# A change to a kernel

A Trainium2 kernel in raw Bass. Each change is traced through the code before it is run; then its result is given, and at the end why.

## The inputs

From the reference program:

~~~python
kernel_name = 'mk_gps_d1_gnn_r8_b8b90d'
~~~

The reference program's inputs, by name, type and shape:

~~~text
x: float32 [6250, 256]
src: int32 [206250]
dst: int32 [206250]
edge_weight: float32 [206250]
L0_gnn_W6: float32 [256, 256]
L0_gnn_b6: float32 [256]
L0_gnn_W7: float32 [256, 256]
L0_gnn_b7: float32 [256]
L0_gnn_Wp: float32 [256, 256]
L0_gnn_bp: float32 [256]
L0_mix_wq: float32 [256, 256]
L0_mix_wk: float32 [256, 256]
L0_mix_wv: float32 [256, 256]
L0_mix_wo: float32 [256, 256]
L0_mix_bo: float32 [256]
L0_mix_ln_k_g: float32 [64]
L0_mix_ln_k_b: float32 [64]
L0_mix_ln_v_g: float32 [64]
L0_mix_ln_v_b: float32 [64]
L0_ffn_Wr: float32 [256, 8]
L0_ffn_br: float32 [8]
L0_ffn_W1: float32 [8, 256, 512]
L0_ffn_b1: float32 [8, 512]
L0_ffn_W2: float32 [8, 512, 256]
L0_ffn_b2: float32 [8, 256]
L0_ffn_gamma: float32 [256]
L0_ffn_beta: float32 [256]
~~~

## The kernel

This version passes the check below. Parts that the changes do not touch are left out, as marked.

~~~python
import concourse.bass as bass
from concourse import mybir
from contextlib import ExitStack
N = 6250
D = 256
E = 206250
NE = 8
F = 512
CAPACITY = 977.0
P = 128
W = 32
QT = 4
R = 125
NT = N // R
HI = -(-N // P)
AW = max(HI * P, N + W)
TR = -(-E // P)
ND = 18
KT = 30
GR = 6
GT = GR * QT
NG = -(-(TR - KT * ND) // GT)
NQ = NG * GR
NR = NG * QT
# ... lines 25 to 35 stand in the diff
PD = 13
RT = 7
HR = NT * RT
ZB = 96
ZX = 64
# ... lines 41 to 43 left out
RQ = 6
TW = 258
# ... lines 46 to 48 left out
CHUNKS = [(c, min(4, NT - c)) for c in range(0, NT, 4)]
NC = len(CHUNKS)
# ... lines 51 to 59 left out
RF = 3
FIRST = 6
# ... lines 62 to 68 stand in the diff
HK = R + 2 * NT
XC = D + 1
AP_ = NT * P
PW = AP_ // PA
BATCHES = [(t, min(DB, T - t)) for t in range(0, T, DB)]
def size_of(d):
    return KT if d < ND else GT
def tile_of(d):
# ... lines 77 to 98 stand in the diff
    if _j < NG:
        ORDER.append(("g", _j))
FIRST_TILE = {}
_t = 0
# ... lines 103 to 106 left out
for _x in range(NX):
    FIRST_TILE["c", ND + _x] = FIRST_TILE["g", GX[_x]]
for _g in range(NG):
    for _j in range(QT):
        FIRST_TILE["r", QT * _g + _j] = FIRST_TILE["g", _g] + GR * _j
# ... lines 112 to 117 stand in the diff
LO_MAX = {u: LO_MIN[u] + 2 * SL for u in PARTS}
ORIGIN = {u: max(LO_MIN[u], 0) // CR * CR for u in PARTS}
ADD_AT = [{min((p + 1) * GR + TURN, NQS[L] + 1): p for p in range(len(SG[L]))} for L in range(2)]
LAST = max(*ADD_AT[0], *FIN_AT[0], *ADD_AT[1], *FIN_AT[1])
ADDED = []
# ... lines 123 to 130 left out
ADD_NO = [{u: k for k, (_, u) in enumerate(order)} for order in ADDED]
ADD_STEP = [{u: s for s, u in order} for order in ADDED]
NU = [len(order) for order in ADDED]
# ... lines 134 to 137 left out
    return sum(1 for at, _ in ADDED[0] if at < s)
def ready_step(L, rows):
    return 1 + max(ADD_STEP[L][u] for u in PARTS_OF[L] if LO_MIN[u] < rows)
def hidden_steps():
    at, s = {}, 0
    for i in range(NT):
# ... lines 144 to 146 left out
        at[s] = i
        s += 1
    return at
# ... lines 150 to 156 stand in the diff
def chunk_segments(n):
    return (["scl", "hid0", "relu0", "hid1", "relu1"] + [f"{k}{t}" for t in range(0, n, 2) for k in ("out", "add")]
            + ["stat", "aggr", "inv", "norm", "tr0", "cp0", "tr1", "cp1"])
def stream_steps():
    plan = []
    for c in range(NC - 2):
        at = ready_step(1, (CHUNKS[c][0] + CHUNKS[c][1]) * R)
# ... lines 164 to 166 left out
    at = ready_step(1, (CHUNKS[NC - 2][0] + CHUNKS[NC - 2][1]) * R)
    plan += [(at, [seg]) for seg in a[:4]]
    a = a[4:]
    at = ready_step(1, N)
# ... lines 171 to 173 left out
    for at, segs in plan:
# ... lines 175 to 182 left out
for _u in PARTS:
    _low = min(LO_MAX[_u] + (W if _u[0] == "r" else P), N) - CR
    assert LO_MAX[_u] + P - ORIGIN[_u] <= CR + SP_
    assert _u not in ADD_STEP[0] or all(_freed[i] < ADD_STEP[0][_u] for i in range(NT) if i * R < _low), _u
    _late = [c for c in range(NC) if CHUNKS[c][0] * R < _low]
    assert _u not in ADD_STEP[1] or all(_freed1[c] < ADD_STEP[1][_u] for c in _late), _u
fp32 = mybir.dt.float32
i32 = mybir.dt.int32
# ... lines 191 to 197 stand in the diff
    rows = [[f(u) for u in PARTS] for f in (LO_MIN.get, LO_MAX.get, ORIGIN.get)]
    return rows[0] + rows[1] + rows[2] + [
        W - 0.5, 0.5, 0.5, 0.5, 0.5, RT - 0.5, 0.5, RT - 0.5, P - RT + 0.5, 0.5 - (ZB - RT), 0.5, -1e-4, 0.0, -1e-20,
        1e15, 0.5 - (ZX - RT)]
def gnn_block(nc, srcT, srcR, dstT, dstR, dstO, wO, wT, x, W6, b6, W7, b7, Wp, bp, wkvT, woT, wq, bo, lng, lnb,
              Wr, br, W1, b1, W2, b2, gamma, beta, need, out):
    ctx = ExitStack()
    with ctx:
        def sb(name, shape, dt=fp32):
            return ctx.enter_context(nc.sbuf_tensor(name, shape, dt))
        def dram(name, shape, dt=fp32):
            return nc.dram_tensor(name, shape, dt, kind="Internal").ap()
# ... lines 210 to 213 left out
        xtd = dram("xtd", [NC, P, 2 * 4 * R])
        x2d = dram("x2d", [N, D])
        x2nd = dram("x2nd", [N, D])
        x2t = dram("x2t", [NC, P, 2 * 4 * R])
# ... lines 218 to 224 stand in the diff
        srcf = src[:, :].bitcast(fp32)
        rel = sb("rel", [P, TA])
        wn = sb("wn", [P, TA])
        accb = sb("accb", [P, 3 * (CR + SP_)])
# ... lines 229 to 231 left out
        X = xb[:, :].rearrange("p (t c) -> p t c", c=XC)
        ab = sb("ab", [P, 2 * AP_ + 8])
        A = [ab[0:R, k * AP_:(k + 1) * AP_].rearrange("p (h c) -> p h c", c=P) for k in range(2)]
        A1 = [ab[0:R, k * AP_ + 1:(k + 1) * AP_ + 1].rearrange("p (h c) -> p h c", c=P) for k in range(2)]
# ... lines 236 to 243 left out
        agd = sb("agd", [P, XC])
        mlb = sb("mlb", [P, 2 * MLS * (HR + R)])
# ... lines 246 to 263 stand in the diff
        lnp = sb("lnp", [P, 4 * D])
        LNG, LNB_ = lnp[:, 0:2 * D], lnp[:, 2 * D:4 * D]
        bo_b, bp_b, BOP = lnp[:, 0:D], lnp[:, D:2 * D], lnp[:, 2 * D:3 * D]
        kvb = sb("kvb", [P, 2056])
# ... lines 268 to 274 left out
        h8 = sb("h8", [P, 4, 8])
        st = sb("st", [P, 2, LNB, 6])
        mv = sb("mv", [P, 2, LNB, 2])
        rs = sb("rs", [P, 2, LNB])
# ... lines 279 to 286 stand in the diff
        Sf = Sb[:, :, :, :].rearrange("p s j c -> p (s j c)")
# ... lines 288 to 290 left out
        sv = Sf[0:1, 104:120]
# ... lines 292 to 346 left out
        F2 = ring(ab, 2 * 8 * 4 * R, RF)
# ... lines 348 to 354 stand in the diff
            return ap[i * R:(i + 1) * R, 0:D]
        def blocks(ap):
# ... lines 357 to 363 stand in the diff
        s_hh, s_hl, s_wa, s_wp, s_dm = (sem(k) for k in ("s_hh", "s_hl", "s_wa", "s_wp", "s_dm"))
        s_nv, s_nsq, s_nx = (sem(k) for k in ("s_nv", "s_nsq", "s_nx"))
        s_qb, s_rel = sem("s_qb"), sem("s_rel")
        s_dcp, s_dsum, s_rsd, s_flag = (sem(k) for k in ("s_dcp", "s_dsum", "s_rsd", "s_flag"))
        s_g = [sem(f"s_g{i}") for i in range(RQ)]
        s_eq, s_S, s_mm, s_cp, s_tr, s_add, s_dad, s_pass = (
            sem(k) for k in ("s_eq", "s_S", "s_mm", "s_cp", "s_tr", "s_add", "s_dad", "s_pass"))
        s_xs, s_M, s_L, s_az, s_bld, s_ev, s_c0, s_r0, s_mul, s_lc, s_tc = (
            sem(k) for k in ("s_xs", "s_M", "s_L", "s_az", "s_bld", "s_ev", "s_c0", "s_r0", "s_mul", "s_lc", "s_tc"))
        l_as = [sem("l_as0"), sem("l_as1")]
# ... lines 374 to 378 left out
        l_xr, l_w2, l_rdi, l_rb = (sem(k) for k in ("l_xr", "l_w2", "l_rdi", "l_rb"))
        l_ap = [sem(f"l_ap{k}") for k in range(5)]
# ... lines 381 to 398 left out
        def loads_of(n, parity):
            return (n + 1 - parity) // 2
        def kv_copied(s):
            return min(max((s - FIRST) // 5 + 1, 0), NT)
# ... lines 403 to 411 stand in the diff
            return (1, 0) if c == NC - 1 else (0, c)
        def order_of(c, seg):
            kind = [c_ for s in sorted(STREAM_AT) for c_, k in STREAM_AT[s] if k == seg]
            return kind.index(c) + 1
        def stats_until(c):
# ... lines 417 to 430 stand in the diff
                self.e, self.value = e, {}
                self.regs = [[e.alloc_register(f"{name}{k}_{j}") for j in range(4)] for k in range(2)]
            def load(self, group):
                d, q = group
                regs, n = self.regs[(3 * d + q if d < ND else 3 * ND + 2 * (d - ND) + q) % 2], min(4, size_of(d) // 3 - 4 * q)
                self.e.reg_load(regs[0:n], tbt[0:1, d * TK + 4 * q:d * TK + 4 * q + n])
                for j in range(n):
                    self.value[tile_of(d) + TK * q + 3 * j] = self.e.snap(regs[j], min_val=0, max_val=(1 << 3 * TB) - 1)
            def of(self, t):
                j = chunk_of(t)[1] % 3
                v = self.value[t - j]
                if j:
                    v = v >> TB * j
                if j < 2:
                    v = v & ((1 << TB) - 1)
                return v.with_bounds(min_val=0, max_val=P - RT)
        def pe_program(e):
# ... lines 448 to 496 left out
            def hidden(i, s, slowly):
                c0 = base_col(i * R)
# ... lines 499 to 507 left out
                for h in range(2):
                    lhs = accs[:, h, i * R:(i + 1) * R] if slowly else acc[:, h, c0:c0 + R]
                    ins = e.matmul(PS[4][0:R, D:2 * D], lhs, w6[:, h, :], start=h == 0, stop=h == 1)
                ins.then_inc(s_hmm, 1)
            def turn(L, g):
                e.wait_ge(s_cp, L * NG + g + 1)
                bank = PS[g % 2]
# ... lines 515 to 519 left out
            def mm(L, j):
                qi, slot, wd = L * NQ + j, j % RQ, (XC if L == 0 else D)
# ... lines 522 to 524 left out
                if r == 0 and g >= 2:
                    done = ADD_NO[L]["r", QT * SG[L][g - 2] + QT - 1] + 1
                    e.wait_ge(s_add, L * NU[0] + done)
                    if L == 0:
                        e.wait_ge(s_dad, done)
                for k in range(QT):
                    ins = e.matmul(PS[g % 2][k * W:(k + 1) * W, 0:wd], Sb[:, qi % NS, k, :], msg[:, slot * QT + k, 0:wd],
# ... lines 532 to 545 stand in the diff
                if k == 0:
                    if L == 0:
                        e.wait_ge(s_ev, tile_of(d + 1))
                        e.wait_ge(s_r0, r0_before(tile_of(d + 1)))
                        e.wait_ge(s_xs, NT)
                    else:
                        e.wait_ge(l_xr, 16 * 5)
# ... lines 553 to 568 stand in the diff
                for h in range(2):
# ... lines 570 to 576 stand in the diff
                for t in b[:1]:
                    build(t)
                if s in FIN_AT[L]:
                    dense_turn(L, FIN_AT[L][s])
# ... lines 581 to 614 left out
            e.wait_ge(l_wts, 16 * N_WTS)
            e.wait_ge(s_flag, 1)
            flag = e.value_load(flg[0:1, 0:1], min_val=0, max_val=1)
# ... lines 618 to 624 stand in the diff
                    if s in HID_AT:
                        hidden(HID_AT[s], s, True)
            with e.Else():
                for s in range(STEPS0):
                    sums(0, s)
                    kv(s)
# ... lines 631 to 637 stand in the diff
            ins.then_inc(s_mp, 1)
# ... lines 639 to 645 left out
            def stream(c, seg, slowly):
                (i0, n), k = CHUNKS[c], c % 2
                j, ci = half(c)
                wd, c0 = n * R, base_col(i0 * R)
# ... lines 650 to 684 left out
            with e.If(flag != 0):
                slow_sums(1)
# ... lines 687 to 694 stand in the diff
                        stream(c, seg, True)
            with e.Else():
                for s in range(STEPS1):
                    sums(1, s)
                    for c, seg in STREAM_AT.get(s, ()):
                        if c == NC - 1 and seg == "hid0":
                            e.wait_ge(s_add, NU[0] + NU[1])
# ... lines 702 to 709 left out
            def up(c):
                wd = CHUNKS[c][1] * R
# ... lines 712 to 744 left out
        def dve_program(e):
# ... lines 746 to 934 left out
            e.tensor_scalar(fl[0:R, 3:4], fl[0:R, 3:4], -1.0, None, ALU.mult).then_inc(s_st, 1)
# ... lines 936 to 939 left out
            e.wait_ge(s_st, 20)
            e.wait_ge(s_dsum, 2)
            e.tensor_reduce(sv[0:1, 10:14], PS[3][0:1, :].rearrange("p (k m) -> p k m", m=P), AX.X, ALU.max).then_inc(s_st, 1)
            e.tensor_reduce(sv[0:1, 14:15], PS[4][0:1, 0:P], AX.X, ALU.max).then_inc(s_st, 1)
            e.memset(accb[:, :], 0.0).then_inc(s_hz, 1)
            e.wait_ge(s_st, 22)
            e.tensor_scalar(sv[0:1, 11:12], sv[0:1, 11:12], sv[0:1, 13:14], -1.0, ALU.mult, ALU.mult).then_inc(s_st, 1)
# ... lines 947 to 955 stand in the diff
            e.wait_ge(s_flag, 1)
            flag = e.value_load(flg[0:1, 0:1], min_val=0, max_val=1)
            def kv(s):
                i, ph = divmod(s - FIRST, 5)
# ... lines 960 to 963 left out
                if ph == 2:
                    e.wait_ge(s_kmm, i + 1)
                    e.tensor_reduce(h8[0:R, 0, :], ps3, AX.X, ALU.add).then_inc(s_kv, 1)
# ... lines 967 to 1000 left out
            def hidden(i, slowly):
# ... lines 1002 to 1013 left out
                c0 = base_col(i * R)
# ... lines 1015 to 1018 left out
            tile_columns = TileColumns(e, "dt")
            def load_columns(kind, table, n, width, m):
# ... lines 1021 to 1024 left out
                for j in range(m):
                    regs[kind, "at", n + j] = e.snap(regs[kind, j], min_val=0, max_val=width)
            def load_next(L, s):
                if s + 1 in ADD_AT[L]:
# ... lines 1029 to 1037 stand in the diff
                    e.wait_ge(s_mm, qi - NS + 1)
                e.tensor_tensor(Sb[:, qi % NS, :, :], iof[:, 0:W].unsqueeze(1).to_broadcast([P, QT, W]),
                                rel[:, column(L, j):column(L, j) + QT].unsqueeze(2).to_broadcast([P, QT, W]),
                                ALU.is_equal).then_inc(s_eq, 1)
# ... lines 1042 to 1058 left out
            def add(L, g):
                bank = PS[g % 2]
                for j in range(QT):
                    b = regs["run", "at", QT * SG[L][g] + j]
                    settled_window()
                    e.wait_ge(s_tr, L * NG + g + 1)
                    o = acc[:, :, bass.ds(b, W)]
                    e.tensor_tensor(o, o, bank[:, 0:2 * P].rearrange("p (h c) -> p h c", h=2)[:, :, j * W:(j + 1) * W],
                                    ALU.add).then_inc(s_add, 1)
                    if L == 0:
# ... lines 1069 to 1071 left out
                        e.tensor_tensor(o, o, bank[0:1, 2 * P + j * W:2 * P + (j + 1) * W], ALU.add).then_inc(s_dad, 1)
                    added[0] += 1
            def add_chunk(L, d):
                b = regs["chunk", "at", CH[L][d]]
# ... lines 1076 to 1082 stand in the diff
                        e.wait_ge(s_dad, added[0])
                    o = degr[:, bass.ds(b, P)]
# ... lines 1085 to 1091 stand in the diff
                    e.wait_ge(s_bld, builds_before(s - 1))
                n, o, c0 = len(b), s % 2 * MLS, TS + b[0]
                e.tensor_tensor(Mb[:, o:o + n, :], iof[:, 0:HR].unsqueeze(1).to_broadcast([P, n, HR]),
                                rel[:, c0:c0 + n].unsqueeze(2).to_broadcast([P, n, HR]), ALU.is_equal).then_inc(s_M, 1)
# ... lines 1096 to 1101 stand in the diff
                    e.wait_ge(l_as[d % 2], 16 * PA * loads_of(d - 1, d % 2))
                e.memset(A[d % 2][:, :, (ZB if d < ND else ZX):P], 0.0).then_inc(s_az, 1)
            def first_column(t):
# ... lines 1105 to 1116 stand in the diff
                e.wait_ge(w_v, 1)
                e.sem_clear(w_v)
            def slow_tile(L, col, rows):
                settle(e.tensor_copy(slow[:, 0:1], rel[:, bass.ds(col, 1)]))
# ... lines 1121 to 1146 left out
            def slow_sums(L):
# ... lines 1148 to 1168 left out
                for g0, n in SPANS[L]:
                    with e.Fori(0, n) as g:
                        for s in range(RQ):
                            e.wait_ge(s_g[s], g * 64 + 64 * (1 + rounds + L * NG))
                            for j in range(QT):
                                slow_tile(L, g * GT + (GT * g0 + s * QT + j), msg[:, s * QT + j, :])
                            e.sem_inc(s_mm, 1)
                    rounds += n
                def single_rows(t0, n):
                    with e.Fori(0, n) as t:
                        e.sem_inc(w_rf, 1)
# ... lines 1180 to 1182 left out
                for t0, n in SINGLE[L]:
# ... lines 1184 to 1190 stand in the diff
                        hidden(HID_AT[s - 1], True)
                    kv(s)
            with e.Else():
# ... lines 1194 to 1199 left out
                for s in range(STEPS0):
# ... lines 1201 to 1203 left out
                    if s in HID_AT and HID_AT[s] and HID_AT[s] % 8 == 0:
# ... lines 1205 to 1213 stand in the diff
                        add(0, ADD_AT[0][s])
# ... lines 1215 to 1217 left out
                    load_next(0, s)
# ... lines 1219 to 1232 stand in the diff
                (i0, n), k = CHUNKS[c], c % 2
                j, ci = half(c)
                wd, c0 = n * R, base_col(i0 * R)
                B_out = PS[1 if j else 6]
                if seg == "scl" and slowly:
                    e.wait_ge(l_rb, 16 * (c + 1))
                    e.sem_inc(c_scl, 1)
# ... lines 1240 to 1287 left out
            with e.If(flag != 0):
                slow_sums(1)
                e.tensor_copy(slow[:, 9:10], iof[:, 0:1]).then_inc(s_pass, 1)
# ... lines 1291 to 1293 left out
            with e.Else():
# ... lines 1295 to 1298 left out
                for s in range(STEPS1):
                    if s + 2 < NQS[1]:
                        equal(1, s + 2)
# ... lines 1302 to 1307 stand in the diff
                        stream(c, seg, False)
                    load_next(1, s)
                e.tensor_copy(slow[:, 9:10], iof[:, 0:1]).then_inc(s_pass, 1)
# ... lines 1311 to 1405 left out
        def act_program(e):
# ... lines 1407 to 1465 left out
            def lift(L, g):
                wd = XC if L == 0 else D
                e.wait_ge(s_mm, L * NQ + GR * (g + 1))
                if L * NG + g >= 1:
                    e.wait_ge(s_tr, L * NG + g)
                e.activation(ag[:, 0:wd], PS[g % 2][:, 0:wd], ACT.Copy).then_inc(s_cp, 1)
            def lift_chunk(L, d):
                wd = XC if L == 0 else D
# ... lines 1474 to 1480 stand in the diff
                b = tile_columns.of(t)
# ... lines 1482 to 1496 stand in the diff
                        e.wait_ge(l_t1, 16 * NB)
                        e.wait_ge(s_rsd, 3)
                    e.activation(X[0:R, t, 0:D], X[0:R, t, 0:D], ACT.Copy, scale=scl[0:R, t, 1:2]).then_inc(s_xs, 1)
            def slow_rows(L):
                table, wd = (t2, D) if L else (t1, TW)
                at = [e.alloc_register(f"row{L}_{j}") for j in range(16)]
                def single_rows(t0, n):
                    with e.Fori(0, n) as t:
                        e.wait_ge(w_rf, 1)
                        e.sem_clear(w_rf)
                        e.dma_start(srow, srcR[bass.ds(t + t0, 1), :]).then_inc(w_rel, 16)
                        e.wait_ge(w_rel, 16)
                        e.sem_clear(w_rel)
                        for g in range(P // 16):
                            e.reg_load(at, srow[0:1, 16 * g:16 * g + 16])
                            for j in range(16):
                                o = 16 * g + j
                                r_ = e.snap(at[j], min_val=0, max_val=N - 1)
                                e.dma_start(rowb[o:o + 1, 0:wd], table[bass.ds(r_, 1), 0:wd]).then_inc(w_row, 16)
                        if L == 0:
                            e.wait_ge(w_m, 1)
                            e.sem_clear(w_m)
                            e.activation(slow[:, 5:6], slow[:, 4:5], ACT.Sqrt, bias=eps12[:, :]).then_inc(w_sq, 1)
                for t0, n in SINGLE[L]:
                    single_rows(t0, n)
            with e.If(flag != 0):
                e.dma_start(reli, dstT).then_inc(w_rel, 16)
                with e.Fori(0, TS):
                    e.wait_ge(w_m, 1)
                    e.sem_clear(w_m)
# ... lines 1527 to 1544 stand in the diff
                        hidden(HID_AT[s - 1], False)
                    kv(s)
                    if s in HID_AT:
# ... lines 1548 to 1554 stand in the diff
                e.activation(t1s[:, h, :], PS[4 + h][:, 0:D], ACT.Copy).then_inc(s_ma, 1)
            e.wait_ge(s_mp, 2)
            for a_ in range(2):
                e.activation(msb[:, a_, :], PS[6 + a_][:, 0:D], ACT.Copy).then_inc(s_ma, 1)
            def stream(c, seg):
                (i0, n), k = CHUNKS[c], c % 2
                j, ci = half(c)
                wd = n * R
# ... lines 1563 to 1572 left out
                if seg in ("cp0", "cp1"):
                    h = int(seg[-1])
                    e.wait_ge(c_tr[j], 2 * ci + h + 1)
                    if c >= 2:
                        e.wait_ge(l_ct[k], 16 * loads_of(c - 1, k))
                    e.activation(XT[:, k, h, 0:wd], B_tr[:, 0:wd], ACT.Copy, accum_out=cs[:, h, c:c + 1]).then_inc(c_cp[j], 1)
            with e.If(flag != 0):
                for k in range(2):
                    e.wait_ge(l_t2[k], 16 * loads_of(NT, k))
                slow_rows(1)
                for s in range(STEPS1):
                    for c, seg in STREAM_AT.get(s, ()):
                        stream(c, seg)
            with e.Else():
# ... lines 1587 to 1596 stand in the diff
            e.wait_ge(s_sh, GAP)
            e.activation(rt[0:1, 11, 1:2], rt[0:1, 10, 0:1], ACT.Exp).then_inc(s_exp, 1)
            e.activation(slow[:, 0:1], ones[:, 0:1], ACT.Gelu)
            for k in range(2):
                e.wait_ge(l_up[k], 16 * 2)
                e.wait_ge(l_cx[k], 16 * loads_of(NC, k))
            for c in range(NC):
                (i0, n), rr = CHUNKS[c], c % 2
                wd = n * R
# ... lines 1606 to 1677 left out
        def sp_program(e):
            e.dma_start(src[:, :], srcT).then_inc(l_src, 16)
            e.dma_start(wn[:, :], wT).then_inc(l_w, 16)
            for b in range(2):
                e.dma_start(X[0:R, LNB * b:LNB * b + LNB, 0:D], blocks(x)[b]).then_inc(l_x[b], 16)
# ... lines 1683 to 1687 left out
            for to, fr in ((w6, W6), (wkv, wkvT), (wr, Wr)):
                e.dma_start(to[:, :, :], fr.rearrange("(h p) n -> p h n", p=P)).then_inc(l_wts, 16)
# ... lines 1690 to 1696 stand in the diff
            e.dma_start(minsd, red[:, 0, :]).then_inc(l_red, 16)
# ... lines 1698 to 1700 left out
            e.dma_start(maxs, maxsd.rearrange("g c -> (g c)").unsqueeze(0)).then_inc(l_bnd, 16)
            for b in range(NB):
                e.wait_ge(s_nx, LNB * (b + 1))
                e.dma_start(blocks(t1)[b], X[0:R, LNB * b:LNB * b + LNB, 0:D]).then_inc(l_t1, 16)
                if b + 2 < NB:
                    e.dma_start(X[0:R, LNB * b + 2 * LNB:LNB * b + 3 * LNB, 0:D], blocks(x)[b + 2]).then_inc(l_x[b % 2], 16)
# ... lines 1707 to 1709 left out
            def kv_load(i):
                k = i % 2
                if i == 0:
                    e.wait_ge(l_t1, 16 * NB)
                    e.wait_ge(s_st, 16)
# ... lines 1715 to 1717 left out
            def store_A(d, p):
                if p == 0:
                    e.wait_ge(s_ev, tile_of(d + 1))
                    e.wait_ge(s_r0, r0_before(tile_of(d + 1)))
                o = d % 2 * AP_ + p * PW
                e.dma_start(ad[d][:, p * PW:(p + 1) * PW], ab[0:R, o:o + PW]).then_inc(l_as[d % 2], 16)
            def load_A(c, p):
                d = CH[1][c]
# ... lines 1726 to 1737 stand in the diff
                    e.wait_ge(l_t2[k], 16 * loads_of((21, 42, NT, 40, NT)[p], k))
                e.dma_start(X[0:R, NT // 5 * p:NT // 5 * (p + 1), 0:D],
                            t2[N // 5 * p:N // 5 * (p + 1), :].rearrange("(t p) d -> p t d", p=R)).then_inc(l_xr, 16)
# ... lines 1741 to 1747 stand in the diff
                    kv_load(i + 2)
# ... lines 1749 to 1754 left out
                if s == LATE_AT:
                    load_late_weights()
            for k in range(2):
# ... lines 1758 to 1764 stand in the diff
            for p in range(1, 5):
# ... lines 1766 to 1772 left out
            def stream(c, seg):
# ... lines 1774 to 1794 left out
                if seg == "cp1":
                    e.wait_ge(c_cp[j], 2 * ci + 2)
# ... lines 1797 to 1803 stand in the diff
                k = c % RF
# ... lines 1805 to 1807 left out
            for s in range(STEPS1):
                if s == max(MULT_AT[1]) + 1:
                    e.wait_ge(s_mul, 5 * (ND + DX))
                    for k in range(2):
                        e.wait_ge(l_ct[k], 16 * loads_of(RF, k))
# ... lines 1813 to 1917 left out
~~~

## The check

Each version is built for the chip and then run in the instruction-level simulator with its race detector on. The run must end, and the outputs must be finite and agree with the reference within bounds. A version can fail by a data race, a semaphore race, a deadlock, NaN or inf, wrong values, a read of memory that it has not written, or a refusal by the build. The simulator fills memory that was never written with NaN and refuses most reads of bytes that still belong to an earlier tile.

## Change 1, to the kernel above

~~~diff
--- before.py
+++ after.py
@@ -25,11 +25,14 @@
 T = KT * ND + QT * NQ
 TS = QT * NQ
 TD = KT * ND
-NX = 2
-GX = [NG * (x + 1) // NX - 1 - (x + 1 < NX) for x in range(NX)]
+NX = 5
+NY = 3
+YB = 8
+GX = [17, 44, 7, 26, 35]
 SG = [list(range(NG)), [g for g in range(NG) if g not in GX]]
 NQS = [NQ, NQ - GR * NX]
 DX = ND + NX
+DY = DX - NY
 TX = GT * NX
 TA = T + TX
 TDX = TD + TX
@@ -62,7 +65,7 @@
 MLS = 3
 NS = 4
 TURN = 3
-SD = 8
+SD = 6
 PA = 10
 TB = 7
 TK = 12
@@ -77,22 +80,19 @@
     return KT * d if d <= ND else TD + GT * (d - ND)
 def chunk_of(t):
     return divmod(t, KT) if t < TD else (ND + (t - TD) // GT, (t - TD) % GT)
-BUILD_AT = {}
-for _d in range(DX):
+BUILD_AT = [{}, {}]
+for _d in range(DY):
     for _t in range(size_of(_d)):
-        BUILD_AT.setdefault(_d * PD + _t * PD // size_of(_d), []).append(tile_of(_d) + _t)
-FROM1 = 9
-SPAN1 = NQS[1] - 2 - FROM1
+        BUILD_AT[0].setdefault(_d * PD + _t * PD // size_of(_d), []).append(tile_of(_d) + _t)
+assert sorted(GX[NX - NY:]) == GX[NX - NY:]
 MULT_AT = [{}, {}]
 for _d in range(ND):
     for _k in range(NT):
         MULT_AT[0].setdefault((_d + 1) * PD + _k * PD // NT, []).append((_d, _k))
-for _d in range(DX):
-    for _k in range(NT):
-        MULT_AT[1].setdefault(FROM1 + (_d * NT + _k) * SPAN1 // (DX * NT), []).append((_d, _k))
-FIN_AT = [{(d + 2) * PD: d for d in range(ND)}, {FROM1 + (d + 1) * SPAN1 // DX + 2: d for d in range(DX)}]
+FROM1 = 8
+SPAN1 = NQS[1] - 2 - FROM1 - NY * YB
 JD = [((d + 2) * PD - 3) // GR for d in range(ND)]
-assert JD[-1] <= NG and max(len(b) for b in BUILD_AT.values()) <= MLS
+assert JD[-1] <= NG
 ORDER = []
 for _j in range(NG + 1):
     ORDER += [("c", d) for d in range(ND) if JD[d] == _j]
@@ -112,6 +112,17 @@
 COLUMNS = [FIRST_TILE["r", QT * g + j] + r for g in range(NG) for r in range(GR) for j in range(QT)]
 COLUMNS += [FIRST_TILE["c", d] + k for d in range(DX) for k in range(size_of(d))]
 CH = [list(range(ND)), sorted(range(DX), key=lambda d: FIRST_TILE["c", d])]
+FIN_AT = [{(d + 2) * PD: d for d in range(ND)}, {}]
+_t, _n = FROM1, 0
+for _c, _d in enumerate(CH[1]):
+    _a = FROM1 + _n * YB + _c * SPAN1 // DX
+    if _d >= DY:
+        for _t in range(size_of(_d)):
+            BUILD_AT[1].setdefault(_a + _t * YB // size_of(_d), []).append(tile_of(_d) + _t)
+        _n += 1
+    for _k in range(NT):
+        MULT_AT[1].setdefault(FROM1 + _n * YB + (_c * NT + _k) * SPAN1 // (DX * NT), []).append((_c, _k))
+    FIN_AT[1][FROM1 + _n * YB + (_c + 1) * SPAN1 // DX] = _c
 PARTS = [("r", j) for j in range(NR)] + [("c", d) for d in range(DX)]
 PARTS_OF = [PARTS[:NR + ND], [u for u in PARTS if u[0] == "c" or u[1] // QT not in GX]]
 LO_MIN = {u: int(FIRST_TILE[u] * P * N / E) - SL for u in PARTS}
@@ -150,7 +161,7 @@
 HID_AT = hidden_steps()
 STEPS0 = max(max(HID_AT) + 2, LAST + 1)
 KV_STEPS = NT * 5
-LATE_AT = FIRST + max(KV_STEPS + 2, DX * PD - 4)
+LATE_AT = FIRST + max(KV_STEPS + 2, DY * PD - 4)
 assert LATE_AT > ND * PD
 X_AT = {max(at for at, m in MULT_AT[0].items() if (ND - 1, 10 * p + 9) in m) + 1: p for p in (0, 1, 3)}
 assert FIRST + KV_STEPS < STEPS0
@@ -191,7 +202,7 @@
 ALU = mybir.AluOpType
 ACT = mybir.ActivationFunctionType
 AX = mybir.AxisListType
-SPANS = [[(0, NG)], [(a + 1, b - a - 1) for a, b in zip([-1] + GX, GX + [NG]) if b - a > 1]]
+SPANS = [[(0, NG)], [(a + 1, b - a - 1) for a, b in zip([-1] + sorted(GX), sorted(GX) + [NG]) if b - a > 1]]
 SINGLE = [[(TS, TD)], [(TS, TD)] + [(GT * g, GT) for g in GX]]
 N_NEED = 3 * (NR + DX) + 16
 def limits():
@@ -218,7 +229,7 @@
         minsd = dram("minsd", [RG, GW])
         maxsd = dram("maxsd", [RG, GW])
         rsd_in = dram("rsd_in", [N])
-        ad = dram("ad", [DX, R, AP_])
+        ad = dram("ad", [DY, R, AP_])
         tab = sb("tab", [1, NR + DX + DX * TK], i32)
         tbq, tbc, tbt = tab[:, 0:NR], tab[:, NR:NR + DX], tab[:, NR + DX:NR + DX + DX * TK]
         src = sb("src", [P, TA], i32)
@@ -246,18 +257,19 @@
         Mb = mlb[:, 0:2 * MLS * HR].rearrange("p (s c) -> p s c", c=HR)
         Lb = mlb[:, 2 * MLS * HR:2 * MLS * (HR + R)].rearrange("p (s c) -> p s c", c=R)
         iof = sb("iof", [P, max(HR, P)])
-        pidx = sb("pidx", [P, 1])
+        consts = sb("consts", [P, 6])
+        pidx, eps5, eps12, eps30, nhalf = (consts[:, k:k + 1] for k in range(5))
+        flg = consts[0:1, 5:6].bitcast(i32)
         ident = sb("ident", [P, P])
         ones = sb("ones", [P, P])
-        eps5 = sb("eps5", [P, 1])
-        eps12 = sb("eps12", [P, 1])
-        eps30 = sb("eps30", [P, 1])
-        nhalf = sb("nhalf", [P, 1])
         scl = sb("scl", [P, NT, 2])
         rdi_ = sb("rdi", [P, NT + 4])
         rdi, dsq = rdi_[:, 0:NT], rdi_[:, NT:NT + 2]
-        w6 = sb("w6", [P, 2, D])
-        wkv = sb("wkv", [P, 2, 2 * D])
+        wb = sb("wb", [P, 6 * D])
+        w6 = wb[:, 0:2 * D].rearrange("p (h n) -> p h n", h=2)
+        wkv = wb[:, 2 * D:6 * D].rearrange("p (h n) -> p h n", h=2)
+        Mb1 = wb[:, 0:MLS * HR].rearrange("p (s c) -> p s c", c=HR)
+        Lb1 = wb[:, MLS * HR:MLS * (HR + R)].rearrange("p (s c) -> p s c", c=R)
         wr = sb("wr", [P, 2, NE])
         b7c = sb("b7c", [P, 2])
         B6 = sb("B6", [P, D])
@@ -279,8 +291,7 @@
         cs = sb("cs", [P, 2, NC])
         csum = rdi_[:, NT + 2:NT + 4]
         side = sb("side", [P, SD, NT])
-        flg = sb("flg", [1, 1], i32)
-        rt = sb("rt", [1, 16, NE])
+        rt = lnp[0:1, 3 * D:3 * D + 16 * NE].rearrange("p (k e) -> p k e", e=NE)
         rti = rt[0:1, 13, 0:2].bitcast(i32)
         slow = sb("slow", [P, 10])
         srow = mbuf[0:1, 6 * D + TW:6 * D + TW + P].bitcast(i32)
@@ -348,7 +359,7 @@
         GAM, BET, b2bc = (ringb[:, k * D:(k + 1) * D] for k in range(3))
         b2r = ringb[0:1, 3 * D:5 * D].rearrange("p (k d) -> p k d", k=2)
         PS = [ctx.enter_context(nc.psum_tensor(f"ps{i}", [P, 512], fp32)) for i in range(8)]
-        psb = [PS[k][0:R, 0:HR].rearrange("p (h r) -> p h r", r=RT) for k in (2, 7)]
+        psb = [PS[k][0:R, 0:HR].rearrange("p (h r) -> p h r", r=RT) for k in (2, 7, 4, 5)]
         def rows_of(ap, c):
             return ap[CHUNKS[c][0] * R:(CHUNKS[c][0] + CHUNKS[c][1]) * R, :].rearrange("(t p) d -> p t d", p=R)
         def tile_rows(ap, i):
@@ -357,7 +368,7 @@
             return ap[:, 0:D].rearrange("(b t p) d -> b p t d", t=LNB, p=R)
         s_const = sem("s_const")
         l_src, l_w, l_dR, l_ins, l_nb, l_wts = (sem("l_" + k) for k in ("src", "w", "dR", "ins", "nb", "wts"))
-        N_WTS = 8
+        N_WTS = 7
         l_x = [sem("l_x0"), sem("l_x1")]
         l_t1, l_red, l_bnd, l_dego = (sem(k) for k in ("l_t1", "l_red", "l_bnd", "l_dego"))
         s_dig, s_pc, s_st = (sem(k) for k in ("s_dig", "s_pc", "s_st"))
@@ -403,9 +414,9 @@
         def hidden_issued(s):
             return sum(1 for at in HID_AT if at + 1 <= s)
         def builds_before(s):
-            return sum(len(b) for at, b in BUILD_AT.items() if at < s)
+            return sum(len(b) for at, b in BUILD_AT[0].items() if at < s)
         def batches_before(s):
-            return sum(1 for at in BUILD_AT if at < s)
+            return sum(1 for at in BUILD_AT[0] if at < s)
         def base_col(rows):
             return rows % CR
         def half(c):
@@ -417,14 +428,20 @@
             kind = [c_ for s in sorted(STREAM_AT) for c_, k in STREAM_AT[s] if k == "stat"]
             return sum(CHUNKS[c_][1] for c_ in kind[:kind.index(c) + 1])
         def slot_of(t):
-            s = next(at for at, b in BUILD_AT.items() if t in b)
-            return s % 2 * MLS + BUILD_AT[s].index(t)
+            if t >= tile_of(DY):
+                return t % MLS
+            s = next(at for at, b in BUILD_AT[0].items() if t in b)
+            return s % 2 * MLS + BUILD_AT[0][s].index(t)
+        def hots_of(t):
+            return (Lb1, Mb1) if t >= tile_of(DY) else (Lb, Mb)
+        def bank_of(t):
+            return t % 2 + 2 * (t >= tile_of(DY))
         def r0_before(t):
             return t - sum(1 for d in range(DX) if tile_of(d) < t)
-        def chunk_bank(L, d):
-            return PS[3 + L * (d % 2)]
-        def tables_at(s):
-            first = [chunk_of(t) for t in BUILD_AT.get(s + 1, ())]
+        def loaded(c):
+            return sum(1 for d in CH[1][:c + 1] if d < DY)
+        def tables_at(L, s):
+            first = [chunk_of(t) for t in BUILD_AT[L].get(s + 1, ())]
             return [(d, k // TK) for d, k in first if k % TK == 0]
         class TileColumns:
             def __init__(self, e, name):
@@ -532,14 +549,18 @@
                                    start=r == 0, stop=r == GR - 1)
                 ins.then_inc(s_mm, 1)
             def build(t):
-                s = next(at for at, b in BUILD_AT.items() if t in b)
-                e.wait_ge(s_M, batches_before(s) + 1)
+                if t < tile_of(DY):
+                    s = next(at for at, b in BUILD_AT[0].items() if t in b)
+                    e.wait_ge(s_M, batches_before(s) + 1)
+                else:
+                    e.wait_ge(s_M, len(BUILD_AT[0]) + t - tile_of(DY) + 1)
                 e.wait_ge(s_L, t + 1)
                 if t >= 2:
                     e.wait_ge(s_ev, t - 1)
                     if r0_before(t - 1):
                         e.wait_ge(s_c0, r0_before(t - 1))
-                e.matmul(PS[(2, 7)[t % 2]][0:R, 0:HR], Lb[:, slot_of(t), :], Mb[:, slot_of(t), :],
+                low, high = hots_of(t)
+                e.matmul(PS[(2, 7, 4, 5)[bank_of(t)]][0:R, 0:HR], low[:, slot_of(t), :], high[:, slot_of(t), :],
                          start=True, stop=True).then_inc(s_bld, 1)
             def dense(L, d, k):
                 wd = XC if L == 0 else D
@@ -553,16 +574,19 @@
                     if L == 0 and d >= 1:
                         e.wait_ge(s_add, ADD_NO[0]["c", d - 1] + 1)
                         e.wait_ge(s_dad, ADD_NO[0]["c", d - 1] + 1)
-                    if L == 1 and d >= 2:
-                        e.wait_ge(s_add, NU[0] + ADD_NO[1]["c", CH[1][d - 2]] + 1)
-                if L == 1 and k % 10 == 0:
-                    e.wait_ge(l_ap[k // 10], 32 * (d + 1))
+                    if L == 1 and d >= 1:
+                        e.wait_ge(s_add, NU[0] + ADD_NO[1]["c", CH[1][d - 1]] + 1)
+                    if L == 1 and CH[1][d] >= DY:
+                        e.wait_ge(s_ev, tile_of(CH[1][d] + 1))
+                        e.wait_ge(s_r0, r0_before(tile_of(CH[1][d] + 1)))
+                if L == 1 and k % 10 == 0 and CH[1][d] < DY:
+                    e.wait_ge(l_ap[k // 10], 32 * loaded(d))
                 lhs = A[d % 2 if L == 0 else 0][:, k, :]
-                ins = e.matmul(chunk_bank(L, d)[:, 0:wd], lhs, X[0:R, k, 0:wd], start=k == 0, stop=k == NT - 1)
+                ins = e.matmul(PS[3][:, 0:wd], lhs, X[0:R, k, 0:wd], start=k == 0, stop=k == NT - 1)
                 if k % 10 == 9:
                     ins.then_inc(s_mul, 1)
             def dense_turn(L, d):
-                bank = chunk_bank(L, d)
+                bank = PS[3]
                 e.wait_ge(s_lc, L * ND + d + 1)
                 if L == 0:
                     e.matmul(bank[0:1, 2 * P:3 * P], agd[:, D:D + 1], ident[:, :], start=True, stop=True)
@@ -570,7 +594,7 @@
                     ins = e.transpose(bank[:, h * P:(h + 1) * P], agd[:, h * P:(h + 1) * P], ident[:, :])
                 ins.then_inc(s_tc, 1)
             def sums(L, s):
-                b = BUILD_AT.get(s, []) if L == 0 else []
+                b = BUILD_AT[L].get(s, [])
                 m = MULT_AT[L].get(s, [])
                 if s < NQS[L]:
                     mm(L, s)
@@ -618,7 +642,7 @@
             with e.If(flag != 0):
                 slow_sums(0)
                 e.wait_ge(s_pass, 1)
-                e.sem_inc(s_bld, TDX)
+                e.sem_inc(s_bld, tile_of(DY))
                 e.sem_inc(s_mul, 5 * ND)
                 for s in range(STEPS0):
                     kv(s)
@@ -631,7 +655,7 @@
                     if s in HID_AT:
                         hidden(HID_AT[s], s, False)
             e.wait_ge(s_pass, 1)
-            e.wait_ge(l_w2, 16 * 6)
+            e.wait_ge(l_w2, 16 * 7)
             e.wait_ge(s_bd, 5)
             for h in range(2):
                 ins = e.matmul(PS[4 + h][:, 0:D], bdt[:, h, :], wo[:, h, :], start=True, stop=True)
@@ -687,8 +711,8 @@
                 e.wait_ge(s_pass, 2)
                 for s in range(STEPS1):
                     for d, k in MULT_AT[1].get(s, ()):
-                        if k % 10 == 0:
-                            e.wait_ge(l_ap[k // 10], 32 * (d + 1))
+                        if k % 10 == 0 and CH[1][d] < DY:
+                            e.wait_ge(l_ap[k // 10], 32 * loaded(d))
                         if k % 10 == 9:
                             e.sem_inc(s_mul, 1)
                     for c, seg in STREAM_AT.get(s, ()):
@@ -947,9 +971,9 @@
             e.wait_ge(s_st, 23)
             e.tensor_tensor(sv[:, :], sv[:, :], thr, ALU.is_gt).then_inc(s_st, 1)
             e.wait_ge(s_st, 24)
-            e.tensor_reduce(rt[0:1, 14, 0:1], sv[:, :], AX.X, ALU.max).then_inc(s_st, 1)
+            e.tensor_reduce(csum[0:1, 0:1], sv[:, :], AX.X, ALU.max).then_inc(s_st, 1)
             e.wait_ge(s_st, 25)
-            e.tensor_copy(flg[0:1, 0:1], rt[0:1, 14, 0:1]).then_inc(s_flag, 1)
+            e.tensor_copy(flg[0:1, 0:1], csum[0:1, 0:1]).then_inc(s_flag, 1)
             e.wait_ge(l_wts, 16 * N_WTS)
             e.wait_ge(s_hz, 1)
             e.wait_ge(s_rel, 1)
@@ -1029,9 +1053,8 @@
                     load_columns("run", tbq, QT * SG[L][ADD_AT[L][s + 1]], CR + SP_ - W, QT)
                 if s + 1 in FIN_AT[L]:
                     load_columns("chunk", tbc, CH[L][FIN_AT[L][s + 1]], CR + SP_ - P, 1)
-                if L == 0:
-                    for group in tables_at(s):
-                        tile_columns.load(group)
+                for group in tables_at(L, s):
+                    tile_columns.load(group)
             def equal(L, j):
                 qi = L * NQ + j
                 if qi >= NS:
@@ -1076,7 +1099,7 @@
                 settled_window()
                 e.wait_ge(s_tc, L * ND + d + 1)
                 o = acc[:, :, bass.ds(b, P)]
-                e.tensor_tensor(o, o, chunk_bank(L, d)[:, 0:2 * P].rearrange("p (h c) -> p h c", h=2),
+                e.tensor_tensor(o, o, PS[3][:, 0:2 * P].rearrange("p (h c) -> p h c", h=2),
                                 ALU.add).then_inc(s_add, 1)
                 if L == 0:
                     if added[0]:
@@ -1085,7 +1108,7 @@
                     e.tensor_tensor(o, o, PS[3][0:1, 2 * P:3 * P], ALU.add).then_inc(s_dad, 1)
                 added[0] += 1
             def hots(s):
-                b = BUILD_AT.get(s)
+                b = BUILD_AT[0].get(s)
                 if not b:
                     return
                 if builds_before(s - 1):
@@ -1096,6 +1119,20 @@
                 for k in range(n):
                     e.tensor_scalar(Lb[:, o + k, :], iof[:, 0:R], srcf[:, c0 + k:c0 + k + 1], wn[:, c0 + k:c0 + k + 1],
                                     ALU.is_equal, ALU.mult).then_inc(s_L, 1)
+            def hots1(s):
+                for t in BUILD_AT[1].get(s, ()):
+                    e.wait_ge(s_bld, t - MLS + 1)
+                    o, c0 = slot_of(t), TS + t
+                    e.tensor_tensor(Mb1[:, o, :], iof[:, 0:HR], rel[:, c0:c0 + 1].to_broadcast([P, HR]),
+                                    ALU.is_equal).then_inc(s_M, 1)
+                    e.tensor_scalar(Lb1[:, o, :], iof[:, 0:R], srcf[:, c0:c0 + 1], wn[:, c0:c0 + 1],
+                                    ALU.is_equal, ALU.mult).then_inc(s_L, 1)
+            def clear1(s):
+                for t in BUILD_AT[1].get(s + 1, ()):
+                    d, k = chunk_of(t)
+                    if k == 0:
+                        e.wait_ge(s_mul, 5 * (ND + CH[1].index(d)))
+                        e.memset(A[0][:, :, ZX:P], 0.0).then_inc(s_az, 1)
             def clear(d):
                 if d >= 2:
                     e.wait_ge(s_mul, 5 * (d - 1))
@@ -1105,12 +1142,12 @@
                 d, k = chunk_of(t)
                 if k == 0:
                     return
-                n = r0_before(t)
+                n, into = r0_before(t), A[d % 2 if d < DY else 0]
                 e.wait_ge(s_ev, t + 1)
                 e.wait_ge(s_c0, n + 1)
                 if n:
                     e.wait_ge(s_r0, n)
-                o = A[d % 2][:, :, bass.ds(tile_columns.of(t), 1)]
+                o = into[:, :, bass.ds(tile_columns.of(t), 1)]
                 e.tensor_tensor(o, o, side[0:R, n % SD, :].unsqueeze(2), ALU.add).then_inc(s_r0, 1)
             def settle(ins):
                 ins.then_inc(w_v, 1)
@@ -1184,7 +1221,7 @@
                     single_rows(t0, n)
             with e.If(flag != 0):
                 slow_sums(0)
-                e.sem_inc(s_r0, TDX - DX)
+                e.sem_inc(s_r0, tile_of(DY) - DY)
                 e.tensor_copy(slow[:, 8:9], iof[:, 0:1]).then_inc(s_pass, 1)
                 for s in range(STEPS0):
                     if s - 1 in HID_AT:
@@ -1205,9 +1242,9 @@
                         merge()
                     if s in FIN_AT[0]:
                         add_chunk(0, FIN_AT[0][s])
-                    if s % PD == 0 and 1 <= s // PD < DX:
+                    if s % PD == 0 and 1 <= s // PD < DY:
                         clear(s // PD)
-                    for t in BUILD_AT.get(s - 1, ()):
+                    for t in BUILD_AT[0].get(s - 1, ()):
                         first_column(t)
                     hots(s + 1)
                     if s in ADD_AT[0]:
@@ -1219,14 +1256,14 @@
                 e.tensor_copy(slow[:, 8:9], iof[:, 0:1]).then_inc(s_pass, 1)
             e.wait_ge(s_kk, NT)
             e.wait_ge(s_mul, 5 * ND)
-            e.wait_ge(l_as[1], 16 * PA * loads_of(DX, 1))
+            e.wait_ge(l_as[1], 16 * PA * loads_of(DY, 1))
             e.memset(bdt[:, :, :], 0.0).then_inc(s_bd, 1)
             e.wait_ge(s_bd, 1)
             for h in range(2):
                 for o in (0, 64):
                     e.tensor_scalar(bdt[o:o + 64, h, o:o + 64], PS[6][o:o + 64, h * P + o:h * P + o + 64], 1.0 / N, None,
                                     ALU.mult).then_inc(s_bd, 1)
-            e.wait_ge(l_w2, 16 * 6)
+            e.wait_ge(l_w2, 16 * 7)
             e.tensor_tensor(BOP, bo_b, bp_b, ALU.add).then_inc(s_bd, 1)
             e.wait_ge(s_bd, 6)
             def stream(c, seg, slowly):
@@ -1302,6 +1339,10 @@
                         weigh_S(1, s + 2)
                     if s in FIN_AT[1]:
                         add_chunk(1, FIN_AT[1][s])
+                    for t in BUILD_AT[1].get(s - 1, ()):
+                        first_column(t)
+                    clear1(s)
+                    hots1(s + 1)
                     if s in ADD_AT[1]:
                         add(1, ADD_AT[1][s])
                     for c, seg in STREAM_AT.get(s, ()):
@@ -1474,7 +1515,7 @@
                 e.wait_ge(s_mul, 5 * (L * ND + d + 1))
                 if L * ND + d >= 1:
                     e.wait_ge(s_tc, L * ND + d)
-                e.activation(agd[:, 0:wd], chunk_bank(L, d)[:, 0:wd], ACT.Copy).then_inc(s_lc, 1)
+                e.activation(agd[:, 0:wd], PS[3][:, 0:wd], ACT.Copy).then_inc(s_lc, 1)
             tile_columns = TileColumns(e, "at")
             def evict(t):
                 d, k = chunk_of(t)
@@ -1482,15 +1523,16 @@
                 e.wait_ge(s_bld, t + 1)
                 if t >= 1:
                     e.wait_ge(s_ev, t)
+                place, bank = d % 2 if d < DY else 0, psb[bank_of(t)]
                 if k == 0:
                     e.wait_ge(s_az, d + 1)
-                    e.activation(A[d % 2][:, :, bass.ds(b, RT)], psb[t % 2], ACT.Copy).then_inc(s_ev, 1)
+                    e.activation(A[place][:, :, bass.ds(b, RT)], bank, ACT.Copy).then_inc(s_ev, 1)
                     return
-                e.activation(A1[d % 2][:, :, bass.ds(b, RT - 1)], psb[t % 2][:, :, 1:RT], ACT.Copy).then_inc(s_ev, 1)
+                e.activation(A1[place][:, :, bass.ds(b, RT - 1)], bank[:, :, 1:RT], ACT.Copy).then_inc(s_ev, 1)
                 n = r0_before(t)
                 if n >= SD:
                     e.wait_ge(s_r0, n - SD + 1)
-                e.activation(side[0:R, n % SD, :].unsqueeze(2), psb[t % 2][:, :, 0:1], ACT.Copy).then_inc(s_c0, 1)
+                e.activation(side[0:R, n % SD, :].unsqueeze(2), bank[:, :, 0:1], ACT.Copy).then_inc(s_c0, 1)
             def scale_rows(s):
                 for t in range(4 * s, min(4 * s + 4, NT)):
                     if t == 0:
@@ -1527,18 +1569,18 @@
                     e.activation(slow[:, 5:6], slow[:, 4:5], ACT.Sqrt, bias=eps12[:, :]).then_inc(w_sq, 1)
                 slow_rows(0)
                 e.wait_ge(s_pass, 1)
-                e.sem_inc(s_ev, TDX)
+                e.sem_inc(s_ev, tile_of(DY))
                 for s in range(STEPS0):
                     if s - 1 in HID_AT:
                         hidden(HID_AT[s - 1], True)
                     kv(s)
             with e.Else():
-                for group in tables_at(-1):
+                for group in tables_at(0, -1):
                     tile_columns.load(group)
                 for s in range(STEPS0):
                     if s + 1 in ADD_AT[0]:
                         lift(0, ADD_AT[0][s + 1])
-                    for t in BUILD_AT.get(s, ()):
+                    for t in BUILD_AT[0].get(s, ()):
                         evict(t)
                     scale_rows(s)
                     if s - 1 in HID_AT:
@@ -1548,7 +1590,7 @@
                         degree_root(HID_AT[s])
                     if s + 1 in FIN_AT[0]:
                         lift_chunk(0, FIN_AT[0][s + 1])
-                    for group in tables_at(s):
+                    for group in tables_at(0, s):
                         tile_columns.load(group)
             e.wait_ge(s_mp, 1)
             for h in range(2):
@@ -1587,10 +1629,14 @@
                 for s in range(STEPS1):
                     if s + 1 in ADD_AT[1]:
                         lift(1, ADD_AT[1][s + 1])
+                    for t in BUILD_AT[1].get(s, ()):
+                        evict(t)
                     for c, seg in STREAM_AT.get(s, ()):
                         stream(c, seg)
                     if s + 1 in FIN_AT[1]:
                         lift_chunk(1, FIN_AT[1][s + 1])
+                    for group in tables_at(1, s):
+                        tile_columns.load(group)
             for n, o in enumerate((2, 4)):
                 e.wait_ge(s_sh, n + 1)
                 e.activation(rt[0:1, o, :], rt[0:1, o, :], ACT.Exp).then_inc(s_exp, 1)
@@ -1690,7 +1736,6 @@
             e.dma_start(B6[:, :], b6.rearrange("a d -> (a d)").partition_broadcast(P)).then_inc(l_wts, 16)
             e.dma_start(LNG, lng.rearrange("a d -> (a d)").partition_broadcast(P)).then_inc(l_wts, 16)
             e.dma_start(LNB_, lnb.rearrange("a d -> (a d)").partition_broadcast(P)).then_inc(l_wts, 16)
-            e.dma_start(rt[0:1, 0, :], br).then_inc(l_wts, 16)
             e.dma_start(b7c[:, :], b7.rearrange("a (h p) -> p (a h)", p=P),
                         allow_slow_non_contiguous=True).then_inc(l_wts, 16)
             e.wait_ge(s_qb, 2)
@@ -1726,12 +1771,13 @@
                 for q in range(2 * p, 2 * p + 2):
                     e.dma_start(ab[0:R, q * PW:(q + 1) * PW], ad[d][:, q * PW:(q + 1) * PW]).then_inc(l_ap[p], 16)
             def load_late_weights():
-                e.wait_ge(s_bld, TDX)
+                e.wait_ge(s_bld, tile_of(DY))
                 e.wait_ge(s_kk, NT)
                 for to, fr in ((wo, woT), (wqs, wq), (w7, W7), (wp, Wp)):
                     e.dma_start(to[:, :, :], fr.rearrange("(h p) n -> p h n", p=P)).then_inc(l_w2, 16)
                 e.dma_start(bo_b, bo.rearrange("a d -> (a d)").partition_broadcast(P)).then_inc(l_w2, 16)
                 e.dma_start(bp_b, bp.rearrange("a d -> (a d)").partition_broadcast(P)).then_inc(l_w2, 16)
+                e.dma_start(rt[0:1, 0, :], br).then_inc(l_w2, 16)
             def reload_X(p):
                 e.wait_ge(s_mul, 5 * (ND - 1) + p + 1)
                 for k in range(2):
@@ -1741,7 +1787,7 @@
             kv_load(0)
             kv_load(1)
             for s in range(STEPS0):
-                if s % PD < PA and 1 <= s // PD <= DX:
+                if s % PD < PA and 1 <= s // PD <= DY:
                     store_A(s // PD - 1, s % PD)
                 i, ph = divmod(s - FIRST, 5)
                 if ph == 1 and 0 <= i < NT - 2:
@@ -1758,7 +1804,7 @@
                 e.wait_ge(l_xs[k], 16 * loads_of(NT, k))
                 e.wait_ge(l_t2[k], 16 * loads_of(NT, k))
             e.wait_ge(s_mul, 5 * (ND - 1))
-            e.wait_ge(l_as[0], 16 * PA * loads_of(DX, 0))
+            e.wait_ge(l_as[0], 16 * PA * loads_of(DY, 0))
             load_A(0, 0)
             for p in (2, 4):
                 reload_X(p)
@@ -1797,7 +1843,7 @@
                     e.dma_start(x2t[c].rearrange("p (h n) -> p h n", h=2), XT[:, k, :, :]).then_inc(l_ct[k], 16)
             refill = {}
             for d in range(DX - 1):
-                for p in range(5):
+                for p in range(5 if CH[1][d + 1] < DY else 0):
                     at = max(s for s, m in MULT_AT[1].items() if (d, 10 * p + 9) in m) + 1
                     refill.setdefault(at, []).append((d, p))
             def fetch_up(c):
~~~

### Trace

1. The diff, hunk by hunk.
- Constants: `NX` 2→5, `NY = 3`, `YB = 8`, hand-ordered `GX`, `DY = DX - NY`; `SD` 8→6.
- Schedules: `BUILD_AT` becomes a pair; `FROM1`, `SPAN1`, `MULT_AT[1]` and `FIN_AT[1]` are recomputed, the last without `+ 2`. `LATE_AT` and `SPANS` follow.
- Memory: `ad` shrinks to `DY`; `consts` packs small constants and `flg`; `wb` holds `w6` and `wkv`, with `Mb1`/`Lb1` over them; `rt` moves into `lnp`; `psb` gains banks 4 and 5.
- Helpers: `slot_of`, `hots_of`, `bank_of`, `loaded`, `tables_at(L, s)`. `N_WTS` 8→7, `l_w2` 6→7 loads.
- PE: `build` has a layer-1 form; `dense` uses only PS[3] and waits for the previous chunk's add; `dense_turn` uses PS[3]; `sums` builds in both layers.
- DVE: flag through `csum`; new `hots1`, `clear1`; `first_column` in layer 1.
- ACT: `evict` and table loads in layer 1. SP: stores limited to `DY`, `br` loaded late, refill skips built chunks.

2. The numbers. TR = 1612, so NG = ceil((1612 - 540) / 24) = 45, NQ = 270, NR = 180. With NX = 5, `NQS[1]` = 270 - 30 = 240, DX = 23, DY = 20, `tile_of(DY)` = 540 + 48 = 588, TDX = 660. SPAN1 = 240 - 2 - 8 - 24 = 206. All `GX` entries are below 45, and `GX[2:]` = [7, 26, 35] is sorted, so the new assertion holds.

3. Does `SBUF` space grow? `src`, `rel` and `wn` each gain 72 columns, 864 bytes together. `tab` goes from 440 to 479 words, +156. `side` loses 400, `rt` loses 512. The six small tensors become 24 bytes in one. The net is close to zero; nothing suggests a space refusal.

4. Do `Mb1` and `Lb1` fit `wb`? 3 · (350 + 125) = 1425 columns of 1536. Their first use is in layer 1. Layer-0 readers of `w6` and `wkv` come earlier on PE, and DVE passes `e.wait_ge(s_kk, NT)` before its layer-1 code. The completion of the last `hidden` matmul relative to DVE depends partly on lines left out.

5. `flg` and `rt`. The flag maximum now lands in `csum[0:1, 0:1]`, and `e.wait_ge(s_st, 25)` stands before the copy that reads it. The new `rt` lies in `LNB_`. `br` is loaded in `load_late_weights` after `e.wait_ge(s_kk, NT)`, beside the `bp_b` load into the same tensor. Both 7-load waits match: four matrices, two biases, `br`. The early loads lose one, matching `N_WTS = 7`.

6. Layer 0 with `SD = 6`. ACT waits `s_r0 >= n - 5` before overwriting a side slot. At most three tiles are built per step, and DVE adds the tiles of step s - 1 in step s. The slot six back therefore belongs to a tile evicted by step s - 2, which DVE handles in step s - 1. No circle appears there.

7. The layer-1 order. `JD` starts 3, 6, 8, 10, so `CH[1]` starts 0, 1, 20, 2, 3. The chunks c = 0 and c = 1 are stored ones, with `_n` = 0. `loaded(0)` = 1 and `loaded(1)` = 2, while `loaded(2)` stays 2 because chunk 20 is built; `load_A` adds 2 · 16 per part. These counts agree.

8. Chunk c = 0 by hand. `MULT_AT[1]` puts k at step 8 + k · 206 // 1150.
- k = 0: step 8.
- k = 25: 5150 // 1150 = 4, step 12.
- k = 49: 10094 // 1150 = 8, step 16.

`FIN_AT[1]` has key 8 + 0 + 206 // 23 = 8 + 8 = 16. Chunk 1, k = 0, is at 8 + 10300 // 1150 = 16 as well. Step 16 therefore holds the last products of chunk 0, its turn, and the first product of chunk 1. The old key carried `+ 2`.

9. In what order does PE run step 16? The hunk at `def sums` ends with `mm(L, s)`, and the next printed lines are `for t in b[:1]: build(t)`, then `if s in FIN_AT[L]: dense_turn(L, FIN_AT[L][s])`. Nothing between them walks `m`. The products of a step must be issued in the omitted part after the turn. Layer 0 fits that order: chunk d - 1 turns at (d + 1) · 13, its last product is at d · 13 + 12, and chunk d starts at (d + 1) · 13.

10. The waits at step 16. PE's `dense_turn(1, 0)` waits `s_lc >= 1 * 18 + 0 + 1 = 19`. The only source of the nineteenth count is ACT's `lift_chunk(1, 0)`, called at its step 15 since `s + 1 in FIN_AT[1]`. It waits `s_mul >= 5 * (18 + 0 + 1) = 95`. Layer 0 leaves 90. Chunk 0 adds one at each of k = 9, 19, 29, 39, 49, and the fifth is attached to k = 49, in PE's step 16 behind the turn. `s_mul` stays at 94, ACT stays in the lift, `s_lc` stays at 18, and PE never reaches k = 49. The circle is closed by program order on two engines.

11. Could the omitted lines rescue it by another order? Were all products issued before the turn, `dense(1, 1, 0)` would be in the same step. It now waits `s_add >= NU[0] + ADD_NO[1]["c", CH[1][0]] + 1`. DVE's `add_chunk` makes that increment after `s_tc`, which comes from the very turn behind it. That order hangs too, and the printed placement is the first one anyway.

12. Is it only chunk 0? For c = 1, k = 49 is at 8 + 99 · 206 // 1150 = 8 + 17 = 25, and the turn is at 8 + 412 // 23 = 25. For c = 2 (built, `_n` = 1), k = 49 is at 16 + 30694 // 1150 = 42 and the turn at 16 + 618 // 23 = 42. For c = 22, k = 49 is at 32 + 1149 · 206 // 1150 = 237, against a turn at 32 + 206 = 238, so the last chunk alone would be free. The hang has come long before.

13. The built chunks, briefly. Chunk 20 builds at steps 25 to 32, three per step. The matmul waits use the `c` index correctly, and so does `clear1`, through `CH[1].index(d)`. The builds reuse banks 4 and 5, whose other users are partly left out. All of this lies after step 16.

14. Weighing. On the fast path (flag 0) PE and ACT meet the circle of step 10 at layer-1 step 16 on every schedule. No earlier fault was found in layer 0, allocation or the new loads, though the omitted assertions over `ADD_STEP` and `_freed1` cannot be evaluated. The forecast is a deadlock: PE in `dense_turn(1, 0)` on `s_lc`, ACT in `lift_chunk(1, 0)` on `s_mul`, and the rest waiting behind them.

Verdict before the run: it deadlocks (chance of passing: 6 in 100).

### Result

The version deadlocked.

~~~text
DeadlockException: Deadlock detected!
simulate(): machine quiescent with 29 timeline(s) still parked — deadlock:
  Core 0: PE waits for ACT, ACT waits for PE.
  The program has branches, so an instruction said to be still to come may never run.
  Core 0: PE is stuck at I-11355 (Matmult, kernel.py:594): s_lc (Sem153) is 18 and must be >= 19. ACT I-62851 (Activation, kernel.py:1518) would add 1, but comes 1 instruction after I-62850, where ACT is stuck; 22 more instructions would add to it.
  Core 0: ACT is stuck at I-62850 (EventSemaphore, just before kernel.py:1518): s_mul (Sem152) is 94 and must be >= 95. PE I-11361 (Matmult, kernel.py:585) would add 1, but comes 6 instructions after I-11355, where PE is stuck; 110 more instructions would
~~~

## Trying a fix

Step 10 found this circle: `s_lc` 18 below 19, `s_mul` 94 below 95. Since `PS[3]` serves every chunk, the turn must follow its chunk's last product yet precede the next chunk's first; rounding `MULT_AT[1]` chunk by chunk supplies that, whereas restoring `+ 2` would not.

~~~diff
--- before.py
+++ after.py
@@ -121,7 +121,8 @@
             BUILD_AT[1].setdefault(_a + _t * YB // size_of(_d), []).append(tile_of(_d) + _t)
         _n += 1
+    _a, _z = (FROM1 + _n * YB + x * SPAN1 // DX for x in (_c, _c + 1))
     for _k in range(NT):
-        MULT_AT[1].setdefault(FROM1 + _n * YB + (_c * NT + _k) * SPAN1 // (DX * NT), []).append((_c, _k))
-    FIN_AT[1][FROM1 + _n * YB + (_c + 1) * SPAN1 // DX] = _c
+        MULT_AT[1].setdefault(_a + _k * (_z - _a) // NT, []).append((_c, _k))
+    FIN_AT[1][_z] = _c
 PARTS = [("r", j) for j in range(NR)] + [("c", d) for d in range(DX)]
 PARTS_OF = [PARTS[:NR + ND], [u for u in PARTS if u[0] == "c" or u[1] // QT not in GX]]
~~~

Each chunk has 8 or 9 steps, so k = 49 falls one step before its turn and the next chunk's k = 0 at or after it. Chunk 0 ends at step 15 and turns at 16. `FIN_AT[1]`, the add order and the last product step 237 are unchanged. The remaining risk is the first layer-1 builds, at steps 25 to 32, in banks 4 and 5 and in `wb`, whose other users are partly left out. A pass is more likely than not. Chance of passing: 72 in 100.

The patched version passed the check.

The pass confirms that separating the turn from its chunk's last product ends the hang, and that the builds in banks 4 and 5 and over `wb` hold in this run; the patched version was not run on a chip. It cures the fault and adds no wait. `FIN_AT[1]` and the turn's place before the next chunk's first product stay, so no part of the change is given up. `MULT_AT[0]` already keeps this order.

## Why change 1 failed

The rule comes from the code: a wait cannot be met when the engine that feeds it first needs an increment that the waiting engine issues only after that wait. In `sums`, PE issues a step's turn before the step's products, so a chunk's last product has to lie in an earlier step.

The former `+ 2` and the alternation of PS[3] and PS[4] protected these lines, letting the next chunk's products start before the turn. A chip would hang too (not run), since the Trainium skill's page "Debugging Trainium Hangs" names unsatisfiable semaphore waits as a cause.

The trace in hindsight. The forecast was right and for the real cause. Step 10 decided it.

Step 12 is false in "the last chunk alone would be free". The last product also precedes the turn for c = 18 to 21. For c = 18 the two floors are 195494 // 1150 = 169 and 3914 // 23 = 170. For c = 21 they are 226394 // 1150 = 196 and 4532 // 23 = 197. Five chunks are free, all long after the hang. Step 1 is false in "`ad` shrinks to `DY`": the old `DX` was 18 + 2 = 20 and `DY` is 23 - 3 = 20, so `ad` keeps its size.

Step 9 inferred that the products stand in the left-out part after the turn, and the message confirms it. Steps 4, 13 and 14 left doubts over `wb`, banks 4 and 5 and the assertions over `ADD_STEP` and `_freed1`. Step 14 is false in calling these assertions omitted: they are printed, and only lines that compute their values are left out. The build was reached, so those assertions held, and the patched version passes with the `wb` and bank layout kept.

To carry over. When a software-pipelined schedule is re-spaced, compute for each chunk the step of its last product and of the turn that depends on it. The product has to be issued first. Where both fall in one step, as floor divisions can make them, check which the engine issues first.
